# A change to a kernel

A Trainium2 kernel in raw Bass. Each change is traced through the code before it is run; then its result is given, and at the end why.

## The inputs

From the reference program:

~~~python
kernel_name = 'mk_gnn_resnorm_d4_gnn_r16_19da72'
~~~

The reference program's inputs, by name, type and shape:

~~~text
x: float32 [3125, 160]
src: int32 [103125]
dst: int32 [103125]
edge_attr_16: float32 [103125, 16]
edge_attr_4: float32 [103125, 4]
edge_attr_64: float32 [103125, 64]
edge_attr_8: float32 [103125, 8]
node_vec1: float32 [3125, 1]
L0_gnn_lin1_ws: float32 [64, 64]
L0_gnn_lin1_wv: float32 [32, 32]
L0_gnn_fc_w1: float32 [64, 64]
L0_gnn_fc_w2: float32 [64, 224]
L0_gnn_sc_ws: float32 [64, 96]
L0_gnn_sc_wv: float32 [32, 32]
L0_gnn_lin2_ws: float32 [96, 96]
L0_gnn_lin2_wv: float32 [128, 32]
L1_gnn_gamma_s: float32 [64]
L1_gnn_beta_s: float32 [64]
L1_gnn_gamma_v: float32 [32]
L1_gnn_Ws_src: float32 [64, 64]
L1_gnn_Wv_src: float32 [32, 32]
L1_gnn_Ws_dst: float32 [64, 64]
L1_gnn_Wv_dst: float32 [32, 32]
L1_gnn_W_rbf: float32 [16, 224]
L1_gnn_W_alpha: float32 [96, 64]
L1_gnn_alpha_dot: float32 [1, 4, 16]
L1_gnn_Ws_val: float32 [96, 64]
L1_gnn_Wv_val: float32 [128, 32]
L1_gnn_Wg: float32 [64, 32]
L1_gnn_w2_ss: float32 [64]
L1_gnn_w2_sv: float32 [64]
L1_gnn_w2_vs: float32 [32]
L1_gnn_w2_vv0: float32 [32]
L1_gnn_w2_vv1: float32 [32]
L1_gnn_Ws_vlin: float32 [96, 64]
L1_gnn_Wv_vlin: float32 [128, 32]
L1_gnn_Wps: float32 [64, 64]
L1_gnn_Wpv: float32 [32, 32]
L2_gnn_Wfc1: float32 [16, 64]
L2_gnn_Wfc2: float32 [64, 192]
L2_gnn_Wsc0: float32 [64, 64]
L2_gnn_Wsc1: float32 [32, 32]
L2_gnn_Wl1_0: float32 [64, 64]
L2_gnn_Wl1_1: float32 [32, 32]
L2_gnn_Wl2_s: float32 [96, 64]
L2_gnn_Wl2_v: float32 [96, 32]
L2_gnn_Wa: float32 [96, 1]
L3_gnn_W_sc_s: float32 [64, 64]
L3_gnn_W_sc_v: float32 [32, 32]
L3_gnn_W1_s: float32 [64, 64]
L3_gnn_W1_v: float32 [32, 32]
L3_gnn_W2_s: float32 [96, 64]
L3_gnn_W2_v: float32 [96, 32]
L3_gnn_W3: float32 [96, 1]
L3_gnn_fcW1: float32 [8, 64]
L3_gnn_fcW2: float32 [64, 192]
~~~

## The kernel

This version passes the check below. Parts that the changes do not touch are left out, as marked.

~~~python
from contextlib import ExitStack
import numpy as np
import concourse.bass as bass
# ... lines 4 to 10 stand in the diff
P = 128
TPG = 4
GE = TPG * P
WIN = 20
NB = 32
S, V = 64, 32
D = S + 3 * V
XD = S + 5 * V
H = 4
# ... lines 20 to 26 left out
def over(ap, axis, n):
    a = ap.unsqueeze(axis)
    shape = list(a.shape)
    shape[axis] = n
    return a.to_broadcast(shape)
def rounds(eng, n, step, before=0, after=0, lo=2, U=2):
# ... lines 33 to 43 left out
def hold(eng, k, sem, value):
    eng.wait_ge(sem, value)
    eng.sem_inc(k.held)
class Chain:
    def __init__(self, eng, sem):
        self.eng, self.sem, self.at, self.runs = eng, sem, 0, 0
    def run(self, ins):
        self.runs += 1
        ins.then_inc(self.sem, 1)
        self.at = self.at + 1
        return self.at
    def need(self, value):
        self.eng.wait_ge(self.sem, value)
    def link(self, ins):
        self.need(self.run(ins))
def chained_rounds(eng, chain, n, per_step, step, before=0, after=0):
# ... lines 60 to 72 left out
def phase(nc):
    ctx = ExitStack()
    sems = []
    def sem(name):
        sems.append(nc.alloc_semaphore(name))
        return sems[-1]
    def clear():
        nc.clear_and_free_semaphores(sems)
        nc.all_engine_barrier()
    ctx.callback(clear)
    h = Shared()
    h.ctx = ctx
    h.sb = lambda name, shape, dt=F32: ctx.enter_context(nc.sbuf_tensor(name, shape, dt))
    h.ps = lambda name, shape: ctx.enter_context(nc.psum_tensor(name, shape, F32))
    h.sem = sem
    return h
def setup(nc, k, a):
    with ExitStack() as scope:
        h = phase(nc)
        scope.enter_context(h.ctx)
        J = a["dst_rows"].shape[0] // P
        rows = h.sb("dst_by_group", [P, J, GE], I32)
# ... lines 95 to 104 left out
        loaded, reduced = h.sem("setup_loaded"), h.sem("setup_reduced")
        stored, reread, made = h.sem("setup_stored"), h.sem("setup_reread"), h.sem("setup_made")
        with nc.Block() as block:
            @block.sync
            def _(sp):
                sp.dma_start(rows[:, :, :], a["dst_rows"].rearrange("(p j) e -> p j e", p=P)).then_inc(dst_loaded, 16)
                for t, src in ((dst_f, "dst_t"), (k.src, "src_t"), (k.attr, "attr"),
                               (k.ident, "ident"), (k.iota, "iota"), (lane, "lane")):
                    sp.dma_start(t[:, :], a[src]).then_inc(loaded, 16)
                sp.dma_start(k.y[:, :, :], a["y_t"]).then_inc(loaded, 16)
                sp.wait_ge(reduced, 9)
                sp.dma_start(k.ctl_d.rearrange("(p j) c -> p j c", p=P), ctl[:, :, :]).then_inc(stored, 16)
                sp.wait_ge(stored, 16)
                sp.dma_start(k.ctl[0:1, :, :], k.ctl_d[0:k.G, :].unsqueeze(0)).then_inc(reread, 16)
                sp.dma_start(first_all[:, :, :], k.ctl_d[0:k.G, :].unsqueeze(0).to_broadcast([P, k.G, 4])).then_inc(reread, 16)
                sp.wait_ge(reread, 32)
            @block.vector
            def _(v):
                v.memset(k.ones[:, :], 1.0)
                v.wait_ge(dst_loaded, 16)
                v.tensor_reduce(ends[:, 0, :], rows[:, :, :], AX.X, ALU.min).then_inc(reduced, 1)
                v.tensor_reduce(ends[:, 1, :], rows[:, :, :], AX.X, ALU.max).then_inc(reduced, 1)
                v.wait_ge(reduced, 2)
                v.tensor_tensor(spread[:, :], ends[:, 1, :], ends[:, 0, :], ALU.subtract).then_inc(reduced, 1)
# ... lines 129 to 138 left out
                v.wait_ge(loaded, 16 * 7)
                v.wait_ge(reread, 32)
                v.tensor_scalar(residue[:, :], dst_f[:, :], NB - 1, None, ALU.bitwise_and).then_inc(made, 1)
                v.tensor_scalar(start[:, :], first_all[:, :, 0], NB - 1, None, ALU.bitwise_and).then_inc(made, 1)
                v.tensor_tensor(k.rel[:, :].rearrange("p (g t) -> p g t", t=TPG),
                                dst_f[:, :].rearrange("p (g t) -> p g t", t=TPG),
                                first_all[:, :, 0:1].to_broadcast([P, k.G, TPG]), ALU.subtract).then_inc(made, 1)
# ... lines 146 to 148 left out
                v.tensor_scalar(away[:, :], k.rel[:, :], float(NB), 64.0, ALU.is_ge, ALU.mult).then_inc(made, 1)
                v.wait_ge(made, 6)
                v.tensor_tensor(k.key[:, :], k.key[:, :], away[:, :], ALU.add).then_inc(made, 1)
                v.tensor_scalar(k.hi[:, :], k.lo[:, :], lane[:, 0:1], None, ALU.is_gt).then_inc(made, 1)
# ... lines 153 to 222 stand in the diff
        for t, suffix in ((w, ""), (c, "_c"), (f, "_f")):
            if t is not None:
                sp.dma_start(t, a[name + suffix]).then_inc(loaded, 16)
                n += 16
    return n
def scale_weights(v, chain, tiles):
    for w, c, f, _ in tiles:
        if f is not None:
# ... lines 231 to 233 left out
def project(nc, k, L, a, x, xin, C, tables):
    n = k.NT
    TC = sum(w for _, w in tables)
    with ExitStack() as scope:
# ... lines 238 to 241 left out
        w1 = h.sb(name + "w1", [V, C])
# ... lines 243 to 250 left out
        rows = h.sb(name + "rows", [P, 2, TC])
        pt = h.ps(name + "pt", [P, 2, 512])
        po = h.ps(name + "po", [P, 2, 512])
        loaded, wlink = h.sem(name + "loaded"), h.sem(name + "wlink")
# ... lines 255 to 258 left out
        wready = h.sem(name + "wready")
        with nc.Block() as block:
# ... lines 261 to 276 left out
            def _(pool):
                if L != 1:
                    pool.memset(k.acc_all[:, :], 0.0).then_inc(cleared, 1)
                    pool.wait_ge(cleared, 1)
            @block.scalar
            def _(act):
                def step(t, s, i):
                    if not isinstance(t, int) or t >= 2:
                        hold(act, k, turned, t - 1)
                    act.activation(xs[:, s:s + 1, :], xin[:, bass.ds(t, 1), :], ACT.Copy).then_inc(staged, 1)
                rounds(act, n, step)
# ... lines 288 to 302 left out
            def _(v):
# ... lines 304 to 307 left out
                def step(t, s, i):
# ... lines 309 to 312 left out
                    if inside(t - 1, n):
                        o = 1 - s
                        hold(v, k, product, t)
                        if not isinstance(t, int) or t >= 3:
                            uses = (i - 1 + s) if not isinstance(t, int) else (t - 1) // 2
# ... lines 318 to 326 left out
def collect(nc, k, L, a, C, W, out_all):
# ... lines 328 to 331 left out
    with ExitStack() as scope:
# ... lines 333 to 343 left out
        loaded, wlink, wready = h.sem(name + "loaded"), h.sem(name + "wlink"), h.sem(name + "wready")
# ... lines 345 to 348 left out
            def _(sp):
                load_weights(sp, loaded, weights, a)
            @block.scalar
            def _(act):
                def step(t, s, i):
                    if not isinstance(t, int) or t >= 2:
                        hold(act, k, product, t - 1)
                    act.wait_ge(turned, t + 1)
                    for q, (_, m) in enumerate(chunks):
                        ins = act.activation(st[0:m, s, q, :, :, :].rearrange("p y b n -> p b y n"),
                                             tp[0:m, s, q, :].rearrange("p (b y n) -> p b y n", b=4, y=4), ACT.Copy)
                    ins.then_inc(staged, 1)
                rounds(act, n, step)
# ... lines 362 to 411 left out
def layer_norm(v, act_do, link, k, x, tmp, m, D_=D):
# ... lines 413 to 422 left out
def finish(nc, k, L, a, x, out_all, out):
    n = k.NT
    with ExitStack() as scope:
# ... lines 426 to 431 left out
        loaded, links = h.sem(name + "loaded"), h.sem(name + "links")
# ... lines 433 to 441 left out
        with nc.Block() as block:
            @block.sync
            def _(sp):
                sp.dma_start(x[:, :, :], k.x_d.rearrange("(t p) d -> p t d", p=P)).then_inc(loaded, 16)
                if out is not None:
                    sp.wait_ge(asked, len(jobs) + 1)
                    sp.dma_start(out.rearrange("(t p) d -> p t d", p=P), x[:, :, :]).then_inc(stored, 16)
                    sp.wait_ge(stored, 16)
            @block.scalar
            def _(act):
                for j, job in enumerate(jobs):
                    act.wait_ge(asked, j + 1)
                    job(act).then_inc(answered, 1)
            @block.vector
            def _(v):
                chain = Chain(v, links)
                link = chain.link
                count = [0]
# ... lines 460 to 516 left out
def load_x(nc, k, a, x):
    with ExitStack() as scope:
        h = phase(nc)
        scope.enter_context(h.ctx)
        loaded = h.sem("x_loaded")
        with nc.Block() as block:
            @block.sync
            def _(sp):
                sp.dma_start(x[:, :, :], a["x"].rearrange("(t p) d -> p t d", p=P)).then_inc(loaded, 16)
                sp.wait_ge(loaded, 16)
def equivariant_norm(nc, k, a, x, xn):
    n = k.NT
    with ExitStack() as scope:
# ... lines 530 to 534 left out
        loaded, links = h.sem("en_loaded"), h.sem("en_links")
        asked, answered = h.sem("en_asked"), h.sem("en_answered")
        with nc.Block() as block:
            @block.sync
            def _(sp):
                sp.dma_start(gains[:, :], a["L1_gains"]).then_inc(loaded, 16)
            @block.scalar
            def _(act):
                for j, r in enumerate((1, 2)):
                    act.wait_ge(asked, j + 1)
                    act.activation(m[:, r + 2, :], m[:, r, :], ACT.Sqrt).then_inc(answered, 1)
            @block.vector
            def _(v):
# ... lines 548 to 555 left out
                v.sem_inc(asked)
# ... lines 557 to 559 left out
                v.sem_inc(asked)
# ... lines 561 to 564 left out
                v.wait_ge(loaded, 16)
# ... lines 566 to 577 left out
def blocks_of(eng, k, g, regs):
    eng.load(regs, k.ctl[0:1, bass.ds(g, 1), 2:4])
    return (eng.snap(regs[0], min_val=0, max_val=k.NBLK - 2),
            eng.snap(regs[1], min_val=0, max_val=k.NBLK))
def block_address(eng, k, reg, value):
    eng.reg_alu(reg, eng.to_reg(value), k.NBLK - 2, ALU.min)
# ... lines 584 to 590 stand in the diff
    first_part, second_part = slice(0, 160), slice(160, 416 if cross else 320 + (1 if count else 0))
    vec_part, sca_part = (second_part, first_part) if cross else (first_part, second_part)
    W = 256 if cross else D + (1 if count else 0)
    acc = k.acc_all[:, 0:k.NBLK * W].rearrange("p (b c) -> p b c", c=W)
    with ExitStack() as scope:
# ... lines 596 to 610 stand in the diff
        rows = h.sb(name + "rows", [P, 2, TPG, D])
        feat = h.sb(name + "feat", [P, 2, TPG, NF])
        oh = h.sb(name + "oh", [P, 2, TPG, NB])
        total = h.sb(name + "total", [P, 2, NB]) if count else None
        ohy = h.sb(name + "ohy", [P, 2, TPG, 4, NB])
        rel, key, off, mod = (h.sb(name + part, [P, TPG]) for part in ("rel", "key", "off", "mod"))
# ... lines 617 to 623 stand in the diff
        hid_ready, hidT_ready, w_ready = h.sem(name + "hid_ready"), h.sem(name + "hidT_ready"), h.sem(name + "w_ready")
# ... lines 625 to 630 left out
        with nc.Block() as block:
            @block.sync
# ... lines 633 to 650 stand in the diff
                def step(g, s, i):
                    if not isinstance(g, int) or g >= 2:
                        hold(pool, k, feat_ready, g - 1)
                    hold(pool, k, idx_ready, g + 1)
                    for t in range(TPG):
                        pool.indirect_dma_start(
                            out=rows[:, s, t, :], out_offset=None, in_=k.tab0,
                            in_offset=bass.IndirectOffsetOnAxis(ap=idx[:, s, t:t + 1], axis=0),
                        ).then_inc(rows_in[s], 16)
                rounds(pool, n, step)
            @block.scalar
            def _(act):
                def step(g, s, i):
                    if s == 1 and inside(g + 1, n):
                        if not isinstance(g, int) or g >= 1:
                            hold(act, k, hidT_ready, i + 1)
                        act.wait_ge(hid_ready, i + 2)
                        act.activation(tanh[:, :], hid[:, :], ACT.Tanh, scale=silu_scale / 2).then_inc(tanh_ready, 1)
                    if inside(g + 2, n):
                        if not isinstance(g, int) or g >= 0:
                            hold(act, k, rows_in[s], (i + 1) * (16 * TPG))
                        act.activation(idx[:, s, :], k.src[:, bass.ds(g * TPG + 2 * TPG, TPG)], ACT.Copy).then_inc(idx_ready, 1)
                rounds(act, n, step, before=2)
            @block.tensor
            def _(pe):
                regs = registers(pe, name + "pe")
                def scatter(s, signal):
                    for t in range(TPG):
                        mm = pe.matmul(win[:, s, 0:NF], ohy[:, s, t, :, :].rearrange("p y n -> p (y n)"), feat[:, s, t, :],
                                       start=t == 0, stop=t == TPG - 1)
                    if count:
                        mm = pe.matmul(win[96:P, s, NF:NF + 96], total[:, s, :], k.ones[:, 0:96], start=True, stop=True)
                    mm.then_inc(signal, 1)
                def step(g, s, i):
                    if inside(g, n):
# ... lines 686 to 688 left out
                        for t in range(TPG):
                            mm = pe.matmul(wps[:, s, t, 0:WC], hidT[at:at + 64, t * P:(t + 1) * P], w2[at:at + 64, :],
                                           start=True, stop=True)
# ... lines 692 to 706 stand in the diff
                        pe.wait_ge(feat_ready, g)
# ... lines 708 to 714 left out
                            pe.nop()
# ... lines 716 to 725 stand in the diff
                    return over(k.y[:, bass.ds(g * TPG, TPG), :], 3, NB)
                def link(ins):
                    ins.then_inc(more_link, 1)
                    v.wait_ge(more_link, 1)
                    v.sem_clear(more_link)
                def add(b, s, j):
                    for mask, at in ((k.lo, b), (k.hi, b + 1)):
                        for p, part in ((slice(0, 96), vec_part), (slice(96, P), sca_part)):
                            wide = part.stop - part.start
# ... lines 735 to 737 left out
                def step(g, s, i):
                    if inside(g, n):
# ... lines 740 to 742 left out
                        v.tensor_tensor(oh[:, s, :, :], over(k.iota[:, :], 1, TPG),
                                        over(k.key[:, bass.ds(g * TPG, TPG)], 2, NB), ALU.is_equal).then_inc(oh_ready, 1)
# ... lines 745 to 758 left out
                    if s == 1 and inside(g + 1, n):
                        v.wait_ge(tanh_ready, i + 2)
                        v.scalar_tensor_tensor(hidT[:, :], tanh[:, :], 1.0, hid[:, :], ALU.add, ALU.mult).then_inc(hidT_ready, 1)
# ... lines 762 to 792 left out
def attention_logits(nc, k, a):
    n = k.G
    U = 4
    HEAD, MID, TAIL = 9, 13, 2
    with ExitStack() as scope:
# ... lines 798 to 804 stand in the diff
            free[0] += size
            flat = k.acc_all[:, at:at + size]
# ... lines 807 to 816 stand in the diff
        for key, (r, c) in shapes.items():
            w = cw[key] = scratch(c)[0:r, :]
            parts = [scratch(c)[0:r, :], None]
            if key in ("L1_c3", "L1_c4", "L1_c5"):
                parts[1] = scratch(c)[0:r, :]
# ... lines 822 to 828 stand in the diff
        wy = scratch(TPG, 96)
        t3, red = scratch(TPG, 3, V), scratch(TPG, V)
        x2, cr = scratch(TPG, 2, 3, V), scratch(TPG, 3, V)
        feat = scratch(TPG, 352)
        featT = scratch(3, GE)
        gate, rect = scratch(2, TPG, V), scratch(2, TPG, S)
        t, lk, vec = scratch(TPG, 3, V), scratch(TPG, S), scratch(TPG, 3, V)
        s3, xx = scratch(TPG, 3, V), scratch(TPG, 2, 3, V)
# ... lines 837 to 840 left out
        wps = ps("a_wps", [P, TPG, 256])
        tps = ps("a_tps", [P, 512])
        scal, fv, c2 = ps("a_scal", [P, TPG, 256]), ps("a_fv", [P, TPG, P]), ps("a_c2", [P, TPG, 256])
        small_loaded = sem("a_small_loaded")
        loaded, wlink, wready, gprod = sem("a_loaded"), sem("a_wlink"), sem("a_wready"), sem("a_gprod")
        ein_in = [sem(f"a_ein_in{s}") for s in range(2)]
# ... lines 847 to 856 left out
        def uses(s, i, ahead, of=U):
            return i * (U // of) + (s + ahead) // of
# ... lines 859 to 866 stand in the diff
                load_weights(sp, loaded, tiles, a)
                def step(g, s, i):
                    if inside(g + 5, n):
                        b = (s + 5) % U
                        if not isinstance(g, int) or g >= -1:
                            hold(sp, k, dst_in[b], uses(s, i, 1) * (16 * TPG) + 16 * TPG)
                        sp.dma_start(idx[:, b, :, :].rearrange("p q t -> p (q t)"),
                                     a["ends_t"][bass.ds(g + 5, 1), :, :].rearrange("o p c -> p (o c)")).then_inc(idx_in[b], 16)
# ... lines 875 to 881 stand in the diff
                        hold(sp, k, tail_ops, g * TAIL)
                        sp.dma_start(k.h_d[bass.ds(g - 1, 1), :, :].rearrange("o p d -> p (o d)"),
                                     hrow[:, o, :, :].rearrange("p t d -> p (t d)")).then_inc(h_out[o], 16)
                    if inside(g + 3, n):
                        b = (s + 3) % U
                        sp.dma_start(ybuf[:, b, :, :].rearrange("p t y -> p (t y)"),
                                     a["y10_t"][bass.ds(g + 3, 1), :, :].rearrange("o p c -> p (o c)")).then_inc(y_in[b], 16)
# ... lines 889 to 915 left out
            def _(act):
                def step(g, s, i):
                    o = (s + 1) % 2
                    if inside(g + 1, n):
                        for q, m in enumerate((96, P, P)):
                            hold(act, k, f_turned, (g + 1) * 3 + q + 1)
                            act.activation(featT[0:m, q, :], tps[0:m, :], ACT.Copy).then_inc(f_taken, 1)
# ... lines 923 to 940 left out
                    if inside(g, n):
                        for q, m in enumerate((96, P, P)):
                            hold(act, k, z_turned, g * 3 + q + 1)
                            act.activation(zT[0:m, q, :], tps[0:m, :], ACT.Copy).then_inc(z_taken, 1)
# ... lines 945 to 955 left out
            def _(pe):
                def turn(m, src, col, signal):
                    for q in range(TPG):
                        mm = pe.transpose(tps[0:m, q * P:(q + 1) * P], src[:, q, col:col + m], k.ident[:, :])
                    mm.then_inc(signal, 1)
                def product(q, out, rows, key, srcT, j, start=True, stop=True):
                    return pe.matmul(out, srcT[0:rows, j, q * P:(q + 1) * P], cw[key], start=start, stop=stop)
                def step(g, s, i):
# ... lines 964 to 969 left out
                    for q in range(TPG):
                        if inside(g - 1, n):
                            product(q, c2[:, q, 0:P], 96, "L1_c3", zT, 0)
                            product(q, c2[:, q, S:S + P], P, "L1_c4", zT, 1, stop=False)
                            mm = product(q, c2[:, q, S:S + P], P, "L1_c5", zT, 2, start=False)
                            if q == TPG - 1:
                                mm.then_inc(c2_ready, 1)
# ... lines 977 to 983 left out
                    if inside(g + 2, n):
# ... lines 985 to 993 stand in the diff
                        if not isinstance(g, int) or g >= 0:
                            hold(pe, k, mid_ops, g * MID + 3)
                            hold(pe, k, sig_ready, g + 1)
                    for q in range(TPG):
                        if inside(g + 1, n):
                            product(q, scal[:, q, 0:160], 96, "L1_c0", featT, 0)
                            product(q, fv[:, q, :], P, "L1_c1", featT, 1, stop=False)
                            mm = product(q, fv[:, q, :], P, "L1_c2", featT, 2, start=False)
                            if q == TPG - 1:
                                mm.then_inc(c_ready, 1)
                        if q < 3 and inside(g, n):
# ... lines 1005 to 1008 left out
                                turn(96, zz, 0, z_turned)
# ... lines 1010 to 1027 stand in the diff
                def head(g, s, i):
                    b = s % U
# ... lines 1030 to 1033 left out
                    v.wait_ge(dst_in[b], uses(s, i, 0) * (16 * TPG) + 16 * TPG)
                    hold(v, k, y_in[b], uses(s, i, 0) * 16 + 16)
# ... lines 1036 to 1043 left out
                    v.tensor_tensor(feat[:, :, 96:160], wps[:, :, 96:160], m[:, :, 0:S], ALU.mult).then_inc(head_ops, 1)
# ... lines 1045 to 1048 left out
                    v.tensor_tensor(cr[:, :, :, :], x2[:, :, 0, :, :], x2[:, :, 1, :, :], ALU.subtract).then_inc(head_ops, 1)
                    hold(v, k, head_ops, at + 5)
                    v.tensor_tensor(feat[:, :, S:96], wps[:, :, 160:192], red[:, :, :], ALU.mult).then_inc(head_ops, 1)
                    hold(v, k, head_ops, at + 7)
                    v.tensor_tensor(pair[:, :, :, V:2 * V], over(wps[:, :, 192:224], 2, 3), cr[:, :, :, :], ALU.mult).then_inc(head_ops, 1)
# ... lines 1054 to 1113 left out
def attention_shift(nc, k, a, ex):
    K = next(c for c in range(-(-k.T // P), k.T + 1) if k.T % c == 0)
    B, N1 = k.T // K, K * P
    with ExitStack() as scope:
        h = phase(nc)
        scope.enter_context(h.ctx)
        sb, sem = h.sb, h.sem
        free = [0]
        def scratch(*shape):
            at, size = free[0], int(np.prod(shape))
            free[0] += size
            flat = k.acc_all[0:B, at:at + size]
            return flat.rearrange("p (q c) -> p q c", q=shape[0]) if len(shape) > 1 else flat
# ... lines 1127 to 1131 left out
        rows = sb("w_rows", [H, 512])
# ... lines 1133 to 1144 left out
        with nc.Block() as block:
            @block.sync
            def _(sp):
                flat = a["dst_rows"].rearrange("r e -> (r e)")
                sp.dma_start(d[:, :], flat[0:k.T * P].rearrange("(p j) -> p j", p=B)).then_inc(d_in, 16)
# ... lines 1150 to 1170 left out
            def _(act):
                for q in range(H):
                    act.wait_ge(turned, q + 1)
                    act.activation(x[:, q, :], tp[0:B, q, :], ACT.Copy).then_inc(copied, 1)
                for q in range(H):
                    act.wait_ge(shifted, q + 1)
                    act.activation(x[:, q, :], fwd[:, q, :], ACT.Exp).then_inc(ex_ready, 1)
                for q in range(0, H, 2):
                    act.wait_ge(back, q + 1)
                    to_tiles(lambda out, in_: act.activation(out, in_, ACT.Copy), q).then_inc(stored, 1)
# ... lines 1181 to 1239 left out
        sb, ps, sem = h.sb, h.ps, h.sem
# ... lines 1241 to 1245 left out
        col, row = ps("m_col", [WH, 512]), ps("m_row", [1, 512])
# ... lines 1247 to 1258 left out
            def _(sp):
                with unsorted(sp, "m_sp_flag"):
                    taken(sp, maxima_done)
                    sp.dma_start(k.peaks_d.rearrange("n q -> (n q)").unsqueeze(0),
                                 mx_row[0:1, 0:k.NP, :].rearrange("o n q -> o (n q)")).then_inc(stored, 16)
                    with sp.Fori(0, n) as g:
                        sp.dma_start(idx[:, :], a["ends_t"][bass.ds(g, 1), :, TPG:2 * TPG].rearrange("o p c -> p (o c)")).then_inc(idx_in, 16)
                        taken(sp, group_done)
                    sp.nop()
            @block.gpsimd
            def _(pool):
                with unsorted(pool, "m_pool_flag"):
                    pool.wait_ge(stored, 16)
                    with pool.Fori(0, n) as g:
                        taken(pool, idx_in, 16)
                        for q in range(TPG):
                            pool.indirect_dma_start(
                                out=peak[:, q, :], out_offset=None, in_=k.peaks_d,
                                in_offset=bass.IndirectOffsetOnAxis(ap=idx[:, q:q + 1], axis=0),
                            ).then_inc(peak_in, 16)
                    pool.nop()
            @block.scalar
            def _(act):
                with unsorted(act, "m_act_flag"):
                    with act.Fori(0, n) as g:
                        taken(act, shifted)
                        here = ex[:, bass.ds(g * TPG, TPG), :]
                        act.activation(here, here, ACT.Exp).then_inc(group_done, 1)
                    act.nop()
            @block.tensor
            def _(pe):
                regs = registers(pe, "m_pe")
                with unsorted(pe, "m_pe_flag"):
                    with pe.Fori(0, n) as g:
                        _, more = window_of(pe, k, g, regs)
                        with pe.Fori(0, more + 1) as _r:
                            taken(pe, best_ready)
                            pe.transpose(col[:, 0:P], best[:, :], k.ident[:, :]).then_inc(col_ready, 1)
                            taken(pe, mx_ready)
                            pe.matmul(row[0:1, 0:WH], mx[:, 0:1], k.ident[0:WH, 0:WH], start=True, stop=True).then_inc(row_ready, 1)
                    pe.nop()
# ... lines 1300 to 1303 left out
                def link(ins):
                    ins.then_inc(link_done, 1)
                    taken(v, link_done)
# ... lines 1307 to 1326 left out
def attention_sums(nc, k, ex):
    n = k.G
    U = 4
    W = D + 1
    acc = k.acc_all[:, 0:k.NBLK * W].rearrange("p (b c) -> p b c", c=W)
    half = k.NBLK * W // 2
    with ExitStack() as scope:
        h = phase(nc)
        scope.enter_context(h.ctx)
        sb, ps, sem = h.sb, h.ps, h.sem
# ... lines 1337 to 1346 left out
        with nc.Block() as block:
            @block.sync
            def _(sp):
                def step(g, s, i):
                    if not isinstance(g, int) or g >= U:
                        hold(sp, k, group_done, g - U + 1)
                    if isinstance(g, int) and g == 0:
                        sp.wait_ge(ones_set, 1)
                    sp.dma_start(hin[:, s, :, 0:D],
                                 k.h_d[bass.ds(g, 1), :, :].rearrange("o p (t d) -> p (o t) d", t=TPG)).then_inc(h_in[s], 16)
                rounds(sp, n, step, lo=U, U=U)
            @block.gpsimd
            def _(pool):
                pool.memset(k.acc_all[:, 0:half], 0.0).then_inc(cleared, 1)
            @block.scalar
            def _(act):
                act.activation(k.acc_all[:, half:k.NBLK * W], k.ones[:, 0:1].to_broadcast([P, k.NBLK * W - half]), ACT.Copy,
                               scale=0.0).then_inc(cleared, 1)
            @block.tensor
            def _(pe):
                regs = registers(pe, "s_pe")
                def scatter(o, u, signal):
                    for t in range(TPG):
                        mm = pe.matmul(win[:, o, 0:W], ohx[:, o, t, :, :].rearrange("p q n -> p (q n)"), hin[:, u, t, :],
# ... lines 1371 to 1388 left out
            def _(v):
# ... lines 1390 to 1392 left out
                def link(ins):
                    ins.then_inc(more_link, 1)
                    v.wait_ge(more_link, 1)
                    v.sem_clear(more_link)
# ... lines 1397 to 1404 left out
                def step(g, s, i):
# ... lines 1406 to 1413 left out
                    if inside(g - 1, n):
# ... lines 1415 to 1440 left out
                        v.sem_inc(group_done)
                rounds(v, n, step, after=1, lo=U, U=U)
def gnn_kernel(nc, a, out):
    with ExitStack() as ctx:
        NP = a["x"].shape[0]
        T = a["src_t"].shape[1]
        k = Shared()
        k.NP, k.NT, k.T, k.G = NP, NP // P, T, T // TPG
        k.NACC = NP + WIN
        assert NP * -(-65536 // WIN) < 2 ** 24
        def sb(name, shape, dt=F32):
            return ctx.enter_context(nc.sbuf_tensor(name, shape, dt))
        def dram(name, shape, dt=F32):
            return nc.dram_tensor(name, shape, dt, kind="Internal").ap()
        k.held = ctx.enter_context(nc.semaphore("held"))
# ... lines 1456 to 1459 left out
        k.src = sb("src", [P, T], I32)
        k.rel, k.key = sb("rel", [P, T]), sb("key", [P, T])
        k.lo, k.hi = sb("lo", [P, k.G]), sb("hi", [P, k.G])
        k.ctl = sb("ctl", [1, k.G, 4], I32)
        k.attr = sb("attr", [P, k.NT])
        k.ident, k.iota, k.ones = sb("ident_sb", [P, P]), sb("iota_sb", [P, NB]), sb("ones", [P, P])
# ... lines 1466 to 1468 left out
        k.ctl_d = dram("ctl_d", [a["dst_rows"].shape[0], 4], I32)
        k.tab0, k.tabx0, k.tabx1 = dram("tab0", [NP, D]), dram("tabx0", [NP, XD]), dram("tabx1", [NP, XD])
# ... lines 1471 to 1481 stand in the diff
            project(nc, k, 0, a, x, x, D + 192, [(k.tab0, D)])
        for L in range(4):
            if L == 1:
                attention_logits(nc, k, a)
                with nc.sbuf_tensor("ex", [P, T, H], F32) as ex:
                    attention_shift(nc, k, a, ex)
                    attention_general(nc, k, a, ex)
# ... lines 1489 to 1496 stand in the diff
                collect(nc, k, L, a, C, {0: 256, 1: D + 1, 2: D + 1, 3: D}[L], out_all)
                x = s2.enter_context(nc.sbuf_tensor(f"x_sb{L + 1}", [P, k.NT, D], F32))
                last = L == LAST
                finish(nc, k, L, a, x, out_all, out if last else None)
                if last:
                    break
                if L == 0:
# ... lines 1504 to 1510 left out
def _place(shape, blocks):
    m = np.zeros(shape, np.float32)
    for r, c, b in blocks:
        m[..., r:r + b.shape[0], c:c + b.shape[1]] = b
    return m
def _slots(C, blocks):
    w, c = np.zeros((P, SLOTS, C), np.float32), np.zeros((P, SLOTS, C), np.float32)
    for slot, r, col, b, scale in blocks:
# ... lines 1519 to 1539 left out
def _arrays(i):
    i = {n: np.asarray(v) for n, v in i.items()}
    N, E = i["x"].shape[0], i["src"].shape[0]
    NP = (N + P) // P * P
    G = -(-E // (2 * GE)) * 2
    EP, T = G * GE, G * TPG
    J = -(-G // P)
    def nodes(v):
        return np.concatenate([v, np.zeros((NP - N,) + v.shape[1:], v.dtype)])
    def edge(v, n=EP, fill=0):
        return np.concatenate([v, np.full((n - E,) + v.shape[1:], fill, v.dtype)])
    src, dst = i["src"].astype(np.int32), i["dst"].astype(np.int32)
    f = np.float32
    a = {
# ... lines 1554 to 1562 left out
        "ident": np.eye(P, dtype=f), "iota": np.tile(np.arange(NB, dtype=f), (P, 1)),
        "lane": (np.arange(P) % NB).astype(f)[:, None],
    }
    def inputs(L, blocks, C):
# ... lines 1567 to 1573 left out
        for n, rows in ((0, slice(0, P)), (1, slice(P, D))):
            a[f"L{L}_in{n}"] = w[rows]
            if L != 1:
                a[f"L{L}_in{n}_c"] = c[rows]
    c8, c32 = 1 / 8, 32 ** -0.5
    g = lambda L, n: i[f"L{L}_gnn_{n}"]
    inputs(0, [(0, g(0, "lin1_ws"), g(0, "lin1_wv"), c8, c32), (D, g(0, "sc_ws"), g(0, "sc_wv"), c8, c32)], D + 192)
    inputs(1, [(0, g(1, "Ws_src"), g(1, "Wv_src"), 1, 1), (XD, g(1, "Ws_dst"), g(1, "Wv_dst"), 1, 1)], 2 * XD)
    inputs(2, [(0, g(2, "Wl1_0"), g(2, "Wl1_1"), c8, c32), (D, g(2, "Wsc0"), g(2, "Wsc1"), c8, c32)], 2 * D)
    inputs(3, [(0, g(3, "W1_s"), g(3, "W1_v"), c8, c32), (D, g(3, "W_sc_s"), g(3, "W_sc_v"), c8, c32)], 2 * D)
# ... lines 1584 to 1597 stand in the diff
    w, c = _slots(D + 2, _message_blocks(g(2, "Wl2_s"), g(2, "Wl2_v"), r96 / 64, r3, r96 / 64, None,
                                         (g(2, "Wa"), D, r96 / 64, r96 / 64 * r3)))
    w[D - P, 7, D + 1] = c[D - P, 7, D + 1] = 1
    a["L2_out"], a["L2_out_c"] = w, c
    r10 = 10 ** -0.5 / 8 * (8 ** -0.5 / 2)
# ... lines 1603 to 1609 stand in the diff
    a["L1_valT"], a["L1_Wg"] = Wval.T, g(1, "Wg")
    r2 = 2 ** -0.5
    def const(shape, blocks):
        return _place(shape, [(r, c, np.full(s, v, f)) for r, c, s, v in blocks])
    a["L1_c0"] = _place((96, 160), [(0, 0, Wval), (0, 64, g(1, "W_alpha"))])
# ... lines 1615 to 1642 left out
def kernel(**inputs):
# ... lines 1644 to 1653 left out
    rows = np.empty_like(planar)
    rows[:, _planar_columns()] = planar
    return rows
~~~

## The check

Each version is built for the chip and then run in the instruction-level simulator with its race detector on. The run must end, and the outputs must be finite and agree with the reference within bounds. A version can fail by a data race, a semaphore race, a deadlock, NaN or inf, wrong values, a read of memory that it has not written, or a refusal by the build. The simulator fills memory that was never written with NaN and refuses most reads of bytes that still belong to an earlier tile.

## Change 1, to the kernel above

~~~diff
--- before.py
+++ after.py
@@ -4,7 +4,6 @@
 from concourse import mybir
 F32 = mybir.dt.float32
 I32 = mybir.dt.int32
-BF16 = mybir.dt.bfloat16
 ALU = mybir.AluOpType
 ACT = mybir.ActivationFunctionType
 AX = mybir.AxisListType
@@ -153,70 +152,6 @@
                 v.wait_ge(made, 8)
                 v.tensor_scalar(k.lo[:, :], k.hi[:, :], -1.0, 1.0, ALU.mult, ALU.add).then_inc(made, 1)
                 v.wait_ge(made, 9)
-PAIRS = [(2, 1), (2, 0), (1, 2), (1, 1), (1, 0), (0, 2), (0, 1), (0, 0)]
-def split_scalars(nc, k, name, src, dst):
-    total = src.shape[0] * src.shape[1]
-    cols = total // P
-    n = next(c for c in range(-(-cols // 2048), cols + 1) if cols % c == 0)
-    w = cols // n
-    flat = src.rearrange("r e -> (r e)").rearrange("(p c) -> p c", p=P)
-    out = [dst[j].rearrange("r e -> (r e)").rearrange("(p c) -> p c", p=P) for j in range(3)]
-    with ExitStack() as scope:
-        h = phase(nc)
-        scope.enter_context(h.ctx)
-        x = h.sb(name + "x", [P, 2, w])
-        parts = h.sb(name + "parts", [P, 2, 3, w], BF16)
-        x_in = [h.sem(name + f"x_in{s}") for s in range(2)]
-        out_done = [h.sem(name + f"out_done{s}") for s in range(2)]
-        part_ready, rest_ready = h.sem(name + "part_ready"), h.sem(name + "rest_ready")
-        with nc.Block() as block:
-            @block.sync
-            def _(sp):
-                for c in range(n + 1):
-                    if c < n:
-                        if c >= 2:
-                            sp.wait_ge(part_ready, 3 * (c - 1))
-                        sp.dma_start(x[:, c % 2, :], flat[:, c * w:(c + 1) * w]).then_inc(x_in[c % 2], 16)
-                    if c >= 1:
-                        s = (c - 1) % 2
-                        sp.wait_ge(part_ready, 3 * c)
-                        for j in range(3):
-                            sp.dma_start(out[j][:, (c - 1) * w:c * w], parts[:, s, j, :]).then_inc(out_done[s], 16)
-                for s in range(2):
-                    sp.wait_ge(out_done[s], 48 * ((n + 1 - s) // 2))
-            @block.scalar
-            def _(act):
-                for c in range(n):
-                    s = c % 2
-                    act.wait_ge(x_in[s], 16 * (c // 2 + 1))
-                    if c >= 2:
-                        act.wait_ge(out_done[s], 48 * (c // 2))
-                    for j in range(3):
-                        if j > 0:
-                            act.wait_ge(rest_ready, 2 * c + j)
-                        act.activation(parts[:, s, j, :], x[:, s, :], ACT.Copy).then_inc(part_ready, 1)
-            @block.vector
-            def _(v):
-                for c in range(n):
-                    s = c % 2
-                    for j in range(2):
-                        v.wait_ge(part_ready, 3 * c + j + 1)
-                        v.tensor_tensor(x[:, s, :], x[:, s, :], parts[:, s, j, :], ALU.subtract).then_inc(rest_ready, 1)
-def split_weights(v, link, w, parts, out, masks, rows):
-    for j in range(3):
-        link(v.tensor_copy(parts[j], w))
-        if j < 2:
-            link(v.tensor_tensor(w, w, parts[j], ALU.subtract))
-    link(v.tensor_scalar(out, parts[0], masks[0:rows, 0:1], None, ALU.mult))
-    for j in (1, 2):
-        link(v.scalar_tensor_tensor(out, parts[j], masks[0:rows, j:j + 1], out, ALU.mult, ALU.add))
-def load_parts(sp, ein, parts_d, g, rows, sem, wide=GE):
-    at = 0
-    for j in (2, 1, 0):
-        many = sum(1 for x, _ in PAIRS if x == j)
-        src = parts_d[j][:, bass.ds(g * GE, wide)]
-        sp.dma_start(ein[at:at + many * rows, :], over(src, 0, many)).then_inc(sem, 16)
-        at += many * rows
 def load_weights(sp, loaded, tiles, a):
     n = 0
     for w, c, f, name in tiles:
@@ -584,7 +519,7 @@
     return eng.snap(reg, min_val=0, max_val=k.NBLK - 2)
 def registers(eng, name):
     return [eng.alloc_register(name + part) for part in ("_first", "_more")]
-def messages(nc, k, L, a, eT, parts_d, RW, WC, count, silu_scale):
+def messages(nc, k, L, a, eT, RW, WC, count, silu_scale):
     n = k.G
     cross = WC > 192
     NF = 416 if cross else 320
@@ -596,15 +531,10 @@
         h = phase(nc)
         scope.enter_context(h.ctx)
         name = f"e{L}_"
-        split = parts_d is not None
-        K = RW * len(PAIRS) if split else 2 * RW
-        M1 = 64 if split else P
-        w1 = h.sb(name + "w1", [K, M1])
-        w1_pair = h.sb(name + "w1_pair", [K, 64], BF16) if split else w1
-        w1_parts = [h.sb(name + f"w1_part{j}", [K, 64], BF16) for j in range(3)] if split else None
-        masks = h.sb(name + "masks", [P, 3]) if split else None
+        K = 2 * RW
+        w1 = h.sb(name + "w1", [K, P])
         w2 = h.sb(name + "w2", [P, WC])
-        ein = h.sb(name + "ein", [K, 2 * GE if split else GE], BF16 if split else F32)
+        ein = h.sb(name + "ein", [K, GE])
         hidT = h.sb(name + "hidT", [P, GE])
         tanh = h.sb(name + "tanh", [P, GE])
         idx = h.sb(name + "idx", [P, 2, TPG], I32)
@@ -617,7 +547,7 @@
         hid = h.ps(name + "hid", [P, GE])
         wps = h.ps(name + "wps", [P, 2, TPG, 256])
         win = h.ps(name + "win", [P, 2, 512])
-        loaded, wlink, wready = h.sem(name + "loaded"), h.sem(name + "wlink"), h.sem(name + "wready")
+        loaded = h.sem(name + "loaded")
         ein_in = h.sem(name + "ein_in")
         rows_in = [h.sem(name + f"rows_in{s}") for s in range(2)]
         idx_ready = h.sem(name + "idx_ready")
@@ -633,18 +563,13 @@
             def _(sp):
                 sp.dma_start(w1[:, :], a[f"L{L}_fc1"]).then_inc(loaded, 16)
                 sp.dma_start(w2[:, :], a[f"L{L}_fc2"]).then_inc(loaded, 16)
-                if split:
-                    sp.dma_start(masks[:, :], a[f"masks{RW}"]).then_inc(loaded, 16)
                 def step(g, s, i):
                     if s == 1:
                         return
                     if not isinstance(g, int) or g >= 2:
                         hold(sp, k, hid_ready, i)
-                    if split:
-                        load_parts(sp, ein, parts_d, g, RW, ein_in, 2 * GE)
-                    else:
-                        for u in range(2):
-                            sp.dma_start(ein[RW * u:RW * (u + 1), :], eT[:, bass.ds(g * GE + u * GE, GE)]).then_inc(ein_in, 16)
+                    for u in range(2):
+                        sp.dma_start(ein[RW * u:RW * (u + 1), :], eT[:, bass.ds(g * GE + u * GE, GE)]).then_inc(ein_in, 16)
                 rounds(sp, n, step)
             @block.gpsimd
             def _(pool):
@@ -692,15 +617,9 @@
                         mm.then_inc(w_ready, 1)
                     if s == 1 and inside(g + 1, n):
                         if isinstance(g, int) and g == -1:
-                            pe.wait_ge(loaded, 16 * (3 if split else 2))
-                            pe.wait_ge(wready, 1)
-                        hold(pe, k, ein_in, (i + 2) * (48 if split else 32))
-                        if split:
-                            for u in range(2):
-                                mm = pe.matmul(hid[64 * u:64 * (u + 1), :], w1_pair[:, :], ein[:, u * GE:(u + 1) * GE],
-                                               start=True, stop=True)
-                        else:
-                            mm = pe.matmul(hid[:, :], w1[:, :], ein[:, :], start=True, stop=True)
+                            pe.wait_ge(loaded, 32)
+                        hold(pe, k, ein_in, (i + 2) * 32)
+                        mm = pe.matmul(hid[:, :], w1[:, :], ein[:, :], start=True, stop=True)
                         mm.then_inc(hid_ready, 1)
                     if inside(g - 1, n):
                         o = (s + 1) % 2
@@ -716,10 +635,6 @@
                 rounds(pe, n, step, before=1, after=1)
             @block.vector
             def _(v):
-                if split:
-                    v.wait_ge(loaded, 48)
-                    split_weights(v, Chain(v, wlink).link, w1[:, :], [w[:, :] for w in w1_parts], w1_pair[:, :], masks, K)
-                v.sem_inc(wready)
                 cur = v.alloc_register(name + "block")
                 regs = registers(v, name + "dve")
                 def harmonics(g):
@@ -798,7 +713,6 @@
         h = phase(nc)
         scope.enter_context(h.ctx)
         sb, ps, sem = h.sb, h.ps, h.sem
-        K = 16 * len(PAIRS)
         free = [0]
         def scratch(*shape):
             at, size = free[0], int(np.prod(shape))
@@ -807,10 +721,7 @@
             names = [f"d{j}" for j in range(len(shape))]
             return flat.rearrange(f"p ({' '.join(names)}) -> p {' '.join(names)}",
                                   **{q: w for q, w in zip(names, shape)}) if len(shape) > 1 else flat
-        wr_pair = sb("a_wr_pair", [K, 224], BF16)
-        masks = sb("a_masks", [P, 3])
-        wr = scratch(224)
-        wr_parts = [sb(f"a_wr_part{j}", [K, 224], BF16) for j in range(3)]
+        wr = sb("a_wr", [2 * NB, 224])
         tiles = []
         shapes = {"L1_c0": (96, 160), "L1_c1": (P, P), "L1_c2": (P, P), "L1_c3": (96, P), "L1_c4": (P, P), "L1_c5": (P, P)}
         cw = {}
@@ -822,7 +733,7 @@
             tiles.append((w, *parts, key))
         valT, wg = sb("a_valT", [S, 96]), sb("a_wg", [S, V])
         adot = scratch(S)
-        ein = sb("a_ein", [K, 2, GE], BF16)
+        ein = sb("a_ein", [2 * NB, 2, 2 * P])
         idx = sb("a_idx", [P, U, 2, TPG], I32)
         ybuf = scratch(U, TPG, 10)
         msg = scratch(U, TPG, XD)
@@ -859,8 +770,7 @@
         with nc.Block() as block:
             @block.sync
             def _(sp):
-                sp.dma_start(wr, a["L1_wrbf"]).then_inc(small_loaded, 16)
-                sp.dma_start(masks[:, :], a["masks16"]).then_inc(small_loaded, 16)
+                sp.dma_start(wr[:, :], a["L1_wrbf"]).then_inc(small_loaded, 16)
                 sp.dma_start(valT[:, :], a["L1_valT"]).then_inc(small_loaded, 16)
                 sp.dma_start(wg[:, :], a["L1_Wg"]).then_inc(small_loaded, 16)
                 sp.dma_start(adot, a["L1_adot"]).then_inc(small_loaded, 16)
@@ -875,7 +785,8 @@
                     if inside(g + 3, n):
                         if not isinstance(g, int) or g >= -1:
                             hold(sp, k, w_ready, g + 2)
-                        load_parts(sp, ein[:, (s + 3) % 2, :], k.e16_parts, g + 3, 16, ein_in[(s + 3) % 2])
+                        sp.dma_start(ein[:, (s + 3) % 2, :],
+                                     a["e16_h"][bass.ds(g + 3, 1), :, :].rearrange("o k e -> k (o e)")).then_inc(ein_in[(s + 3) % 2], 16)
                     if inside(g - 1, n):
                         o = (s + 1) % 2
                         hold(sp, k, hs_ready, g)
@@ -985,9 +896,11 @@
                         o = s % 2
                         if isinstance(g, int) and g == -2:
                             pe.wait_ge(wready, 1)
-                        hold(pe, k, ein_in[o], uses(s, i, 2, 2) * 48 + 48)
-                        for q in range(TPG):
-                            mm = pe.matmul(wps[:, q, 0:224], ein[:, o, q * P:(q + 1) * P], wr_pair[:, :], start=True, stop=True)
+                        hold(pe, k, ein_in[o], uses(s, i, 2, 2) * 16 + 16)
+                        for j in range(2):
+                            for u in range(2):
+                                rows = slice(NB * u, NB * u + NB)
+                                mm = pe.matmul(wps[:, 2 * u + j, 0:224], ein[rows, o, j * P:(j + 1) * P], wr[rows, :], start=True, stop=True)
                         mm.then_inc(w_ready, 1)
                     if inside(g + 1, n):
                         hold(pe, k, f_taken, (g + 2) * 3)
@@ -1010,18 +923,17 @@
                             else:
                                 hold(pe, k, z_taken, g * 3 + q)
                                 turn(P, zz, (96, 224)[q - 1], z_turned)
-                pe.wait_ge(small_loaded, 16 * 5)
+                pe.wait_ge(small_loaded, 16 * 4)
                 pe.matmul(scal[0:96, 0, 0:V], valT[:, :], wg[:, :], start=True, stop=True).then_inc(gprod, 1)
                 rounds(pe, n, step, before=2, after=1, lo=U, U=U)
             @block.vector
             def _(v):
-                v.wait_ge(small_loaded, 16 * 5)
+                v.wait_ge(small_loaded, 16 * 4)
                 v.wait_ge(loaded, 16 * (2 * len(tiles) + 3))
                 v.wait_ge(gprod, 1)
                 wchain = Chain(v, wlink)
                 wchain.link(v.tensor_copy(cw["L1_c0"][:, 128:160], scal[0:96, 0, 0:V]))
                 scale_weights(v, wchain, tiles)
-                split_weights(v, wchain.link, wr, [w[:, :] for w in wr_parts], wr_pair[:, :], masks, K)
                 v.sem_inc(wready)
                 def planes(y, at, many=3):
                     return y[:, :, at:at + many].unsqueeze(3).to_broadcast([P, TPG, many, V])
@@ -1471,11 +1383,6 @@
         k.peaks_d = dram("peaks_d", [NP, H])
         k.x_d, k.h_d = dram("x_d", [NP, D]), dram("h_d", [k.G, P, TPG * D])
         setup(nc, k, a)
-        EP = a["e16T"].shape[1]
-        k.e16_parts = [dram(f"e16_part{j}", [16, EP], BF16) for j in range(3)]
-        k.e8_parts = [dram(f"e8_part{j}", [8, EP], BF16) for j in range(3)]
-        split_scalars(nc, k, "s16_", a["e16T"], k.e16_parts)
-        split_scalars(nc, k, "s8_", a["e8T"], k.e8_parts)
         edges = {0: ("e64T", 64, 224, False, 1 / 8), 2: ("e16T", 16, 192, True, 1 / 4), 3: ("e8T", 8, 192, False, 8 ** -0.5)}
         with nc.sbuf_tensor("x_sb0", [P, k.NT, D], F32) as x:
             load_x(nc, k, a, x)
@@ -1489,8 +1396,7 @@
                     attention_sums(nc, k, ex)
             else:
                 eT, RW, WC, count, scale = edges[L]
-                parts_d = {0: None, 2: k.e16_parts, 3: k.e8_parts}[L]
-                messages(nc, k, L, a, a[eT], parts_d, RW, WC, count, scale)
+                messages(nc, k, L, a, a[eT], RW, WC, count, scale)
             C = {0: 192, 1: D, 2: D + 2, 3: D + 1}[L]
             with ExitStack() as s2:
                 out_all = s2.enter_context(nc.sbuf_tensor(f"out_all{L}", [P, k.NT, C], F32))
@@ -1584,14 +1490,10 @@
     order = np.r_[0:64, 128:160, 64:128, 160:192, 192:224]
     swapped = np.r_[order[96:192], order[0:96]]
     a["L0_fc1"] = _place((P, P), [(0, 0, g(0, "fc_w1")), (64, 64, g(0, "fc_w1"))])
-    a["L2_fc1"], a["L3_fc1"] = np.tile(g(2, "Wfc1"), (len(PAIRS), 1)), np.tile(g(3, "fcW1"), (len(PAIRS), 1))
+    for L, name, r in ((2, "Wfc1", 16), (3, "fcW1", 8)):
+        a[f"L{L}_fc1"] = _place((2 * r, P), [(0, 0, g(L, name)), (r, 64, g(L, name))])
     a["L0_fc2"] = np.tile(g(0, "fc_w2")[:, order], (2, 1))
     a["L2_fc2"], a["L3_fc2"] = np.tile(g(2, "Wfc2")[:, swapped], (2, 1)), np.tile(g(3, "fcW2")[:, swapped], (2, 1))
-    for r in (16, 8):
-        m = np.zeros((P, 3), f)
-        for q, (_, j) in enumerate(PAIRS):
-            m[q * r:(q + 1) * r, j] = 1
-        a[f"masks{r}"] = m
     r3, r96 = 3 ** -0.5, 96 ** -0.5
     a["L0_out"], a["L0_out_c"] = _slots(192, _message_blocks(
         g(0, "lin2_ws"), g(0, "lin2_wv"), r96 / 512, r3, 128 ** -0.5 / 512, 2 ** -0.5))
@@ -1603,7 +1505,10 @@
     a["L3_out"], a["L3_out_c"] = _slots(D + 1, _message_blocks(
         g(3, "W2_s"), g(3, "W2_v"), r96 * r10, r3, r96 * r10, None, (g(3, "W3"), D, 0.1 * r96 * r10, 0.1 * r96 * r10 * r3)))
     order1 = np.r_[0:64, 128:160, 64:128, 160:224]
-    a["L1_wrbf"] = np.tile(g(1, "W_rbf")[:, order1], (len(PAIRS), 1))
+    a["L1_wrbf"] = _place((2 * NB, 224), [(NB * u, 0, g(1, "W_rbf")[:, order1]) for u in range(2)])
+    halves = np.zeros((G, 2, NB, 2 * P), f)
+    halves[:, :, 0:16, :] = edge(i["edge_attr_16"]).reshape(G, 2, 2 * P, 16).transpose(0, 1, 3, 2)
+    a["e16_h"] = halves.reshape(G, 2 * NB, 2 * P)
     a["L1_gains"] = np.tile(np.concatenate([g(1, "gamma_s"), g(1, "beta_s"), g(1, "gamma_v")]), (P, 1))
     a["L1_adot"] = np.tile(g(1, "alpha_dot").reshape(1, S), (P, 1))
     Wval, Wvv, Wsl, Wvl = g(1, "Ws_val"), g(1, "Wv_val"), g(1, "Ws_vlin"), g(1, "Wv_vlin")
~~~

### Trace

1. Hunks in order.
   - The `BF16` alias goes.
   - `PAIRS`, `split_scalars`, `split_weights` and `load_parts` go.
   - `messages` loses `parts_d`. `K = 2 * RW`, `w1` is `[K, P]`, and `ein` is `[K, GE]` in fp32. Semaphores `wlink` and `wready` go. SP always issues two `ein` loads, PE waits `loaded` 32 and `ein_in` in steps of 32, and one `hid` matmul runs. The vector preamble goes.
   - `attention_logits`: `wr` becomes its own SBUF tensor `[64, 224]`, and `ein` becomes `[64, 2, 256]` fp32. `small_loaded` drops from five loads to four, `ein_in` from 48 to 16 per use. `wps` is made by four matmuls over 32-row slices.
   - `gnn_kernel` drops the split phases and the DRAM parts.
   - `_arrays`: new `L2_fc1`, `L3_fc1`, `L1_wrbf` and `e16_h`; the masks go.

2. Removed names. Does anything printed still use `BF16`, `PAIRS`, `masks`, `k.e16_parts`, or `wready` inside `messages`? The printed uses are all deleted in the diff: the `v.sem_inc(wready)` and `pe.wait_ge(wready, 1)` pair leave together, and the call `messages(nc, k, L, a, a[eT], RW, WC, count, scale)` matches the new signature. Left-out lines could hold another use; none is visible.

3. Removed phases. `split_scalars` stood between `setup` and `load_x`, and each call ended in a barrier. Does `load_x` now meet unfinished setup work? `setup` has its own `phase`, whose `clear` calls `nc.all_engine_barrier()`. Its DMAs are waited for (`dst_loaded` 16, `loaded` 16*7, `reread` 32, `stored` 16), and `v.wait_ge(made, 9)` covers the vector writes. The barrier of `setup` itself separates the two.

4. `messages`, load side. For g=0, i=0, SP issues rows 0..RW and RW..2RW of `ein`, giving 32 increments. At g=2, i=1, it first holds `hid_ready` 1. PE at g=-1, i=-1 holds `ein_in` at (1)*32 = 32; at g=1, i=0 it holds 64; a middle trip, g=21, i=10, holds 384, after twelve pairs of loads. The last PE build is at g=n-3 (G is even), i=n/2-2, holding 32*n/2, which equals n/2 SP pairs. Can a partial sum meet a wait? The next pair starts only after the `hid` matmul that read the former pair, so every wait is for a full count. The Trainium skill states that only the full 16 of each DMA means that the data has landed, and each 32 here is two full counts with nothing else in flight.

5. `messages`, shapes. L0: RW 64, K 128, the path that layer already took. L2: K 32. L3: K 16, with its second load starting at partition 8, which is a DMA destination and not a compute operand. The matmul is `hid[:, :]` [128, 512], `w1` [K, 128], `ein` [K, 512]: 512 fp32 is 2 KiB, one bank. `_place((2 * r, P), [(0, 0, W), (r, 64, W)])` is block diagonal, so hidden partitions 0..63 hold group g and 64..127 group g+1, exactly where the old `hid[64 * u:64 * (u + 1), :]` put them. Zeros times finite inputs add nothing, and all K rows of `ein` are written. `pe.wait_ge(loaded, 32)` equals the two loads, `w1` and `w2`.

6. `attention_logits`, small loads. `wr`, `valT`, `wg` and `adot` make 4 DMAs and 64 increments. Both PE and vector wait `16 * 4`. PE's wait stands before `rounds`, so `wr` has landed before its first matmul, although the vector no longer produces it. `wready` is still raised after `scale_weights`, and PE waits for it at g=-2 for the `cw` products.

7. Scratch. With `scratch(224)` gone, every later offset falls by 224 floats, so the total shrinks and no overlap arises, since `free[0]` still advances per call. SBUF: `ein` was 2*512*2 = 2048 bytes and is 2*256*4 = 2048. `wr` at 896 bytes replaces 4*448 + 12 bytes. No growth.

8. `ein` ring. SP fills slot `(s + 3) % 2` with group g+3 after `w_ready` reaches g+2, meaning groups 0..g+1 are done; slot (g+3)%2 last held g+1. One DMA each gives 16. PE holds `uses(s, i, 2, 2) * 16 + 16`: for group 0 (g=-2, s=2, i=-1) it is (-1*2 + 2)*16+16 = 16; for group 1 (s=3, i=-1) it is (-2+2)*16+16 = 16 on the other semaphore; for group 2 (s=0, i=0) it is (0+1)*16+16 = 32. For group 42 (g=40, s=0, i=10) it is 21*16+16 = 352, its 22nd fill of slot 0. The last, group n-1 with n even, is the (n/2)th fill of slot 1. Correct.

9. Is releasing `ein` on the last matmul alone sound when matmuls from two row tiles overlap? The order is (j,u) = (0,0), (0,1), (1,0), (1,1); the signal is on (1,1). The Trainium skill's TensorE page states that matmuls finish in program order even when tiled, and that one increment on the last is sound.

10. PSUM and row tiles. Slices 0:32 and 32:64 are two row tiles. The Trainium skill's PSUM page says writes from different row tiles into one bank must not overlap. The printed PSUM tensors are wps 4 KiB, tps 2, scal 4, fv 2, c2 4, in total 16 KiB, the whole memory, so `wps` starts on a bank boundary. Slots `2 * u + j` are 0 and 1 for u=0 (first bank), 2 and 3 for u=1 (second bank). The two row tiles never meet in a bank. Each slice spans 224 of 256 columns and stays inside its bank; `start=True` clears bits only, and nothing accumulates there. Start partitions 0 and 32 are legal tile rows.

11. Can PE overwrite `wps` while the vector reads it? The lines that would order this (964-969, 977-983) are left out and untouched by the diff. The write still falls at the same place in `step`, under those same waits.

12. Values. `halves[g, u, 0:16, e]` is edge g*512 + u*256 + e. Matmul (u, j) takes columns j*128.., so slot 2u+j holds edges (2u+j)*128.., the old q order. Rows 16..31 of each half are zero in both operands, so K=32 gives the 16-term product. `wr` rows 32u..32u+15 hold `W_rbf` with the same `order1`. The DMA source `[1, 64, 256]` becomes [64, 256], matching `ein[:, slot, :]`. fp32 products replace a bf16 decomposition, so accuracy does not fall.

13. Weighing. No fault was found in counts, shapes or banks. The riskiest new access is the pair of row tiles writing `wps`; `wps[:, 2 * u + j, 0:224]` closes it by giving each row tile its own bank. What remains is unseen use of removed names. The forecast is a pass.

Verdict before the run: it passes the check (chance of passing: 91 in 100).

### Result

The version passed the check. It also gave the right result on a Trainium2 chip.

## Why change 1 passed

A near version failed with a data race:

~~~text
PsumBankConflict: PSUM bank conflict (core 0): PE WRITE(a_wps) and the earlier PE WRITE(a_wps) both use PSUM bank 0, partitions 0-31, and nothing orders them: the earlier instruction is PE instruction #2319 and engine PE is only synchronized with PE instructions through #2318. PSUM collision: two Tensor Engine matmuls from different row tiles (stationary operands at SBUF partitions 0 and 32, tiling mode 32x128) write the same PSUM bank quadrant (partitions 0-127 and 0-127) without ordering. The PE array runs different row tiles of one tiling mode concurrently; on trn2 this is NRT error 1004 (PSUM_COLLISION) at 4 or more fp32 columns per matmul and silently wrong sums at 1-2 columns.
[cut]
~~~

From that version to this one (the hunks that bear on the fault; 4 others are left out):

~~~diff
--- before.py
+++ after.py
@@ -898,6 +898,8 @@
                             pe.wait_ge(wready, 1)
                         hold(pe, k, ein_in[o], uses(s, i, 2, 2) * 16 + 16)
-                        for q in (0, 2, 1, 3):
-                            mm = pe.matmul(wps[:, q, 0:224], ein[32 * q:32 * q + 32, o, :], wr[32 * q:32 * q + 32, :], start=True, stop=True)
+                        for j in range(2):
+                            for u in range(2):
+                                rows = slice(NB * u, NB * u + NB)
+                                mm = pe.matmul(wps[:, 2 * u + j, 0:224], ein[rows, o, j * P:(j + 1) * P], wr[rows, :], start=True, stop=True)
                         mm.then_inc(w_ready, 1)
                     if inside(g + 1, n):
~~~

The place most easily broken is the new build of `wps`, where two row tiles of the PE array (stationary rows 0-31 and 32-63) run in one group. The Trainium skill's PSUM page states that different row tiles may not access one bank at the same time and that software must keep them apart.

`wps` has four slots of 256 fp32, or 1 KiB each, so slots 0 and 1 share one bank and slots 2 and 3 the next. `wps[:, 2 * u + j, 0:224]` with `rows = slice(NB * u, NB * u + NB)` gives row tile 0 only slots 0 and 1, and row tile 32 only slots 2 and 3. No bank receives both.

The near version looped `for q in (0, 2, 1, 3)` with stationary rows `32 * q:32 * q + 32` and output slot `q`. Slots 0 and 1 in one bank then came from row tiles 0 and 32. The message names that pair: `a_wps`, bank 0, stationary partitions 0 and 32, no order between them. Putting q=2 between them ordered nothing. The rule stands in both the skill page and the message. The near version's chip run is not shown (not run); the message gives NRT error 1004 at this width.

The trace in hindsight. Step 10 decided it: it placed slots 0 and 1 in one bank for u=0, slots 2 and 3 in the next for u=1, and closed the row-tile hazard with that. The recount agrees: PSUM 4+2+4+2+4 = 16 KiB, and 21*16+16 = 352 for group 42. 

Step 11 and part of step 2 rested on left-out lines. The pass settles, for the simulator, that no removed name is still needed and that the unseen waits protect `wps` from the vector's reads; the chip gave the right result too.

To carry over. When a small-K matmul is split over several row tiles, list for each output slot its row tile and its 2 KiB bank, and check that no bank is written by two row tiles without an order. Interleaving the issue order does not supply one.
